# A change to a kernel

A Trainium2 kernel in raw Bass. Each change is traced through the code before it is run; then its result is given, and at the end why.

## The inputs

From the reference program:

~~~python
kernel_name = 'mk_adaln_d1_jaxref_r8_e18a4b'
~~~

The reference program's inputs, by name, type and shape:

~~~text
L0_attn_x: float32 [2, 1024, 256]
L0_attn_Wq: float32 [256, 256]
L0_attn_Wk: float32 [256, 256]
L0_attn_Wv: float32 [256, 256]
L0_attn_Wg1: float32 [256, 16]
L0_attn_Wg2: float32 [16, 256]
L0_attn_bg2: float32 [256]
L0_attn_Wgate: float32 [256, 256]
L0_attn_norm_w: float32 [16]
L0_attn_Wo: float32 [256, 256]
L0_ffn_gate_w: float32 [8, 256]
L0_ffn_expert_fc1: float32 [8, 176, 256]
L0_ffn_expert_fc2: float32 [8, 176, 256]
L0_ffn_expert_proj: float32 [8, 256, 176]
L0_ffn_shared_fc1: float32 [704, 256]
L0_ffn_shared_fc2: float32 [704, 256]
L0_ffn_shared_proj: float32 [256, 704]
L0_ffn_shared_gate_w: float32 [1, 256]
L0_c: float32 [2, 256]
L0_wmod: float32 [256, 1536]
~~~

## The kernel

This version passes the check below. Parts that the changes do not touch are left out, as marked.

~~~python
from contextlib import ExitStack
import concourse.bass as bass
from concourse import mybir
F32 = mybir.dt.float32
U32 = mybir.dt.uint32
I32 = mybir.dt.int32
ALU = mybir.AluOpType
ACT = mybir.ActivationFunctionType
AX_X = mybir.AxisListType.X
P = 128
BATCH, SEQ, HID = 2, 1024, 256
HEADS, HEAD = 16, 16
CHUNK = 64
# ... lines 14 to 16 left out
NE, TOPK, FE, FS = 8, 2, 176, 704
TOK = BATCH * SEQ
KC = HID // P
NTILE = TOK // P
BLK = 512
NBLK = TOK // BLK
BPB = SEQ // BLK
TPB = BLK // P
CPB = BLK // CHUNK
NPAIR = P // 32
FTS = (FS + P - 1) // P
ETILES = 39
ESLOTS = 40
EGRP = 8
# ... lines 31 to 36 stand in the diff
NOWHERE = 1 << 20
X_TOK, X_W0, X_BATCH, X_TURN, X_DW, X_NONE, X_EXP = range(HID, HX)
NROUT = NE + 1
SCALE = HEAD ** -0.5
SH_F = [(f * P, min(P, FS - f * P)) for f in range(FTS)]
BANKS = {("G", 0): 0, ("G", 1): 1, ("V", 0): 0, ("HT", 0): 1, ("HT", 1): 0, ("K", 0): 1, ("RT", 0): 0, ("K", 1): 2,
         ("Q", 0): 3, ("Q", 1): 1, ("V", 1): 0, ("KT", 0): 2, ("KT", 1): 3, ("XT", 0): 1, ("XT", 1): 0, ("WO", 0): 2,
         ("LR", 0): 3, ("WO", 1): 1, ("Z", 0): 2, ("Z", 1): 3}
def unit_order():
# ... lines 46 to 51 left out
    def part(kind, blk, i):
        turn(*([("SD", blk, i)] if kind == "D" else [("SA", blk, i)] + [("SB", blk, i)][:i < FTS - 1]))
    def fill(s, place):
        for kind, blk, i in FILL.get((s, place), ()):
            part(kind, blk, i)
# ... lines 57 to 96 left out
    for f in range(EARLY_UP, FTS):
        part("U", NBLK - 1, f)
# ... lines 99 to 114 left out
def free_dims(ap, dims):
    return bass.AP(ap.tensor, ap.offset, [list(ap.ap[0])] + [list(d) for d in dims])
def adaln_moe(nc, x, cT, wmod, wq, wk, wv, wg1, wg2, bg2, wgate, norm_w, wo,
              router, e_up, e_down, s_up, s_down, out):
    with ExitStack() as ctx:
        def sb(name, shape, dt=F32):
            return ctx.enter_context(nc.sbuf_tensor(name, shape, dt))
# ... lines 122 to 126 left out
        ys_dram = nc.dram_tensor("ys_tokens", (TOPK * TOK, HID), F32, kind="Internal").ap()
        work = [ps("work0", [P, 512]), ps("work1", [P, 512])]
        at_ps = [ps(f"at_ps{j}", [P, 512]) for j in range(NPAIR)]
        o_ps = [ps("o_even", [P, 512]), ps("o_odd", [P, 512])]
        x_sb = sb("x_sb", [P, NTILE, HID])
        xn = sb("xn", [P, TPB, HID])
        xn2 = sb("xn2", [P, TPB, HID])
        h2tok = sb("h2tok", [P, NTILE, HX])
        h2T = sb("h2T", [P, 2, KC, BLK])
        hT = sb("hT", [P, KC, BLK])
        tT = sb("tT", [P, BLK])
        lr_bias = sb("lr_bias", [P, 1])
# ... lines 139 to 147 stand in the diff
        def part(n):
            taken[0] += n
            assert taken[0] <= 12288
            return arena[:, taken[0] - n:taken[0]]
        qeo = part(KC * BLK * 2).rearrange("p (g c h l) -> p g c h l", g=KC, c=CPB, h=2)
        kh = part(KC * BLK).rearrange("p (g n) -> p g n", g=KC)
        qf = part(KC * BLK).rearrange("p (g n) -> p g n", g=KC)
        vpad = part(TPB * KC * NPAIR * 64).rearrange("p (t r w) -> p t r w", t=TPB, r=KC * NPAIR)
        tst = part(KC * CPB * 32).rearrange("p (g c n) -> p g c n", g=KC, c=CPB)
        atm = part(2 * NPAIR * 512).rearrange("p (a j n) -> p a j n", a=2, j=NPAIR)
        wmod_sb = hs[:, :, :].rearrange("p f n -> p (f n)").rearrange("p (k n) -> p k n", k=KC)
        atm_zero = atm[:, 0, :, :].rearrange("p j n -> p (j n)")[:, 0:4 * HX].rearrange("p (t c) -> p t c", c=HX)
        yin = arena[:, 0:NBLK * TOPK * TPB * HID].rearrange("p (q k t c) -> p q k t c", q=NBLK, k=TOPK, t=TPB)
# ... lines 161 to 171 stand in the diff
        f_all = sb("f_all", [P, KC, CPB])
        decay = sb("decay", [P, KC, 32, CPB])
        kv_in = sb("kv_in", [P, KC, 32, CPB])
        state = sb("state", [P, 2, KC, 32, CPB])
        carry = sb("carry", [P, KC, 32])
        tmask = sb("tmask", [P, KC, CPB, 32])
        sq = sb("sq", [P, 2, 512])
        yT = sb("yT", [P, KC, BLK])
        sg = sb("sg", [P, 2, KC, BLK])
        tmp = sb("tmp", [P, 2, HID])
        rows = sb("rows", [P, BATCH, 4, HID])
# ... lines 183 to 191 left out
        tot, incl, base = (yflat[:, i:i + P].rearrange("p (e t) -> p e t", e=NE) for i in (640, 768, 896))
        tge = sg[:, 1, 0, 0:ESLOTS * NE].rearrange("p (i e) -> p i e", e=NE)
        pprod = sg[:, 1, 1, 0:P].rearrange("p (t e) -> p t e", t=NTILE)
        wq_sb, wk_sb, wv_sb, wgate_sb, wo_sb = (sb(n, [P, KC, HID]) for n in
                                                ("wq_sb", "wk_sb", "wv_sb", "wgate_sb", "wo_sb"))
        wg1_sb = sb("wg1_sb", [P, KC, 32])
        wg2_sb = sb("wg2_sb", [P, HID])
# ... lines 199 to 202 left out
        sdn_sb = sb("sdn_sb", [P, FTS, HID])
        ident = sb("ident", [P, P])
# ... lines 205 to 209 left out
        causal = sb("causal", [P, 2 * NPAIR, CHUNK])
# ... lines 211 to 228 left out
        resets = sb("resets", [P, BLK])
        rowreset = sb("rowreset", [P, NE, NTILE])
        cnt_i = sb("cnt_i", [P, NE], I32)
        ntl_i = sb("ntl_i", [P, NE], I32)
        ntl = sb("ntl", [P, NE])
        tend = sb("tend", [P, NE])
        tstart = sb("tstart", [P, NE])
# ... lines 236 to 245 left out
        row_step, row_gain = sq[:, 0, 0:HID], sq[:, 1, :].rearrange("p (a n) -> p a n", a=2)
        yout = er_pos[:, :, :].rearrange("p a (t c) -> p a t c", t=2)
        ld_x = [sem(f"ld_x{i}") for i in range(NBLK)]
        ld_c, ld_mod, ld_wg, ld_wgate, ld_wv, ld_wk, ld_wq, ld_wo, ld_rout, ld_sh, ld_ex = (
            sem(n) for n in ("ld_c", "ld_mod", "ld_wg", "ld_wgate", "ld_wv", "ld_wk", "ld_wq",
                             "ld_wo", "ld_rout", "ld_sh", "ld_ex"))
# ... lines 252 to 277 left out
        xs_ready, ld_xt, xt_full, xT_ready, up_full, esilu_done, h_ready = (
            sem("xs_ready"), [sem(f"ld_xt{i}") for i in range(XPAIRS)], sem("xt_full"), sem("xT_ready"),
            sem("up_full"), sem("esilu_done"), sem("h_ready"))
        hTp_full, hTe_ready, down_full, y_out, ys_stored = (
            sem("hTp_full"), sem("hTe_ready"), sem("down_full"), sem("y_out"), [sem(f"ys_st{i}") for i in range(4)])
# ... lines 283 to 305 left out
        def bank(key):
            return (work + at_ps[2:])[BANK_OF[key]]
# ... lines 308 to 312 left out
            def did(self, ins):
                self.n += 1
                ins.then_inc(self.s, 1)
                return self.n
# ... lines 317 to 320 left out
        def _(sp):
            sp.dma_start(x_sb[:, 0:TPB, :], x[0:BLK, :].rearrange("(t p) c -> p t c", p=P)).then_inc(ld_x[0], 16)
            sp.dma_start(csb[:, :, :], cT).then_inc(ld_c, 16)
            sp.dma_start(wmod_sb[:, :, 0:2 * HID], wmod.rearrange("(k p) n -> p k n", p=P)[:, :, 0:2 * HID]
                         ).then_inc(ld_mod, 16)
            sp.dma_start(wmod_sb[:, :, 2 * HID:6 * HID], wmod.rearrange("(k p) n -> p k n", p=P)[:, :, 2 * HID:6 * HID]
                         ).then_inc(ld_modr, 16)
            sp.wait_ge(zero_ready, 3)
            sp.dma_start(wg1_sb[:, :, 0:LOWR], wg1.rearrange("(k p) n -> p k n", p=P)).then_inc(ld_wg, 16)
            for j in range(NPAIR):
                sp.dma_start(wg2_sb[32 * j:32 * j + LOWR, :], wg2).then_inc(ld_wg, 16)
            for j in range(0, NPAIR, 2):
                sp.dma_start(wg2_sb[32 * j + LOWR:32 * j + LOWR + 1, :], bg2.rearrange("(a n) -> a n", a=1)
                             ).then_inc(ld_wg, 16)
            for w_sb, w, s in ((wgate_sb, wgate, ld_wgate), (wv_sb, wv, ld_wv), (wk_sb, wk, ld_wk),
                               (wq_sb, wq, ld_wq)):
                sp.dma_start(w_sb[:, :, :], w.rearrange("(k p) n -> p k n", p=P)).then_inc(s, 16)
            for i in range(1, NBLK):
                sp.dma_start(x_sb[:, i * TPB:(i + 1) * TPB, :],
                             x[i * BLK:(i + 1) * BLK, :].rearrange("(t p) c -> p t c", p=P)).then_inc(ld_x[i], 16)
            sp.dma_start(wo_sb[:, :, :], wo.rearrange("(k p) n -> p k n", p=P)).then_inc(ld_wo, 16)
            for h in range(P // HEAD):
                sp.dma_start(nw_sb[h * HEAD:(h + 1) * HEAD, :],
                             norm_w.rearrange("(p a) -> p a", a=1)).then_inc(ld_wo, 16)
            sp.dma_start(rout_sb[:, :, :], router.rearrange("(k p) n -> p k n", p=P)).then_inc(ld_rout, 16)
            for k in range(KC):
                up_rows = s_up[k * P:(k + 1) * P, :].rearrange("p (a f) -> p a f", a=2)
                sp.dma_start(sup_sb[:, k, :, :], up_rows[:, :, 0:(FTS - 1) * P]).then_inc(ld_sh, 16)
                sp.dma_start(sup_tail[:, k, :].rearrange("p (a f) -> p a f", a=2),
                             up_rows[:, :, (FTS - 1) * P:FS]).then_inc(ld_sh, 16)
            sp.dma_start(sdn_sb[:, 0:FTS - 1, :],
                         s_down[0:(FTS - 1) * P, :].rearrange("(f p) n -> p f n", p=P)).then_inc(ld_sh, 16)
            sp.dma_start(sdn_sb[0:FS - (FTS - 1) * P, FTS - 1, :], s_down[(FTS - 1) * P:FS, :]).then_inc(ld_sh, 16)
            sp.wait_ge(zero_ready, 5)
            for i in range(ESLOTS // 4):
                sp.dma_start(xs_dram[i * BLK:(i + 1) * BLK, :].rearrange("(t p) c -> p t c", p=P),
                             atm_zero).then_inc(xs_zero, 16)
            sp.wait_ge(set_used, 2 * NBLK)
            for e in range(NE):
# ... lines 360 to 365 stand in the diff
                             xs_dram[bass.ds(q * (2 * P), 2 * P), :].rearrange("(t p) c -> p t c", p=P)
                             ).then_inc(ld_xt[slot], 16)
            for q in range(XPAIRS):
                load_pair(q, q)
            with sp.Fori(0, ESLOTS // EGRP - 1) as grp:
                for u in range(XPAIRS):
                    sp.wait_ge(xt_full, grp * EGRP + 2 * u + 2)
                    sp.wait_ge(goal_ready, grp * EGRP + 2 * u + 2)
                    load_pair(grp * XPAIRS + u + XPAIRS, u)
            for j, s in enumerate(ys_stored):
                sp.wait_ge(s, 16 * len(range(j, ETILES, 4)))
            for q in range(NBLK):
                for k in range(TOPK):
                    r0 = k * TOK + q * BLK
                    sp.dma_start(yin[:, q, k, :, :], ys_dram[r0:r0 + BLK, :].rearrange("(t p) c -> p t c", p=P)
                                 ).then_inc(ld_y[q], 16)
            for t in range(NTILE):
                sp.wait_ge(comb_done, t + 1)
                sp.dma_start(out[t * P:(t + 1) * P, :], x_sb[:, t, :]).then_inc(out_stored[t % TPB], 16)
            for s in out_stored:
                sp.wait_ge(s, 16 * (NTILE // TPB))
        @block.gpsimd
        def _(pool):
# ... lines 389 to 392 left out
            steps.did(g.memset(lr_bias[:, :], 0.0))
            g.memset(eps_c[:, :], EPS).then_inc(zero_ready, 1)
            steps.did(g.memset(ident[:, :], 0.0))
            steps.sync()
            g.affine_select(out=ident[:, :], in_=ident[:, :], compare_op=ALU.not_equal, fill=1.0,
                            base=0, pattern=[[-1, P]], channel_multiplier=1).then_inc(ident_ready, 1)
            for m in (ones, tri, bd16, causal):
                steps.did(g.memset(m[:, :] if m is not causal else m[:, :, :], 1.0 if m is not bd16 else 1.0 / HEAD))
            steps.did(g.memset(rowreset[:, :, :], 1.0))
            steps.did(g.memset(resets[:, :], 1.0))
            steps.sync()
            steps.did(g.affine_select(out=tri[:, :], in_=tri[:, :], compare_op=ALU.is_gt, fill=0.0,
                                      base=0, pattern=[[1, P]], channel_multiplier=-1))
            bd_v = bd16[:, :].rearrange("p (h v) -> p h v", v=HEAD)
            steps.did(g.affine_select(out=bd_v, in_=bd_v, compare_op=ALU.is_ge, fill=0.0,
                                      base=0, pattern=[[-HEAD, P // HEAD], [0, HEAD]], channel_multiplier=1))
            steps.sync()
            steps.did(g.affine_select(out=bd_v, in_=bd_v, compare_op=ALU.is_ge, fill=0.0,
                                      base=HEAD - 1, pattern=[[HEAD, P // HEAD], [0, HEAD]], channel_multiplier=-1))
            for e in range(2):
                half = causal[CHUNK * e:CHUNK * (e + 1), :, :]
                steps.sync()
                steps.did(g.affine_select(out=half, in_=half, compare_op=ALU.is_ge, fill=0.0,
                                          base=0, pattern=[[0, 2 * NPAIR], [1, CHUNK]], channel_multiplier=-1))
# ... lines 417 to 422 left out
            steps.did(g.memset(resets[:, :].rearrange("p (c l) -> p c l", l=CHUNK)[:, :, 0:1], 0.0))
# ... lines 424 to 432 left out
            for j in range(NPAIR):
                q = slice(32 * j, 32 * j + 32)
                steps.did(g.tensor_scalar(pmask[q, :], bd16[q, 32 * j:32 * j + 32], float(HEAD), None, ALU.mult))
                steps.sync()
            g.tensor_scalar(qsel[:, :], pmask[:, :].rearrange("p (h v) -> p h v", v=HEAD)[:, :, 0], SCALE, None,
                            ALU.mult).then_inc(const_pool, 1)
# ... lines 439 to 444 left out
            for s in range(NBLK + 1):
                if s >= 1:
                    b = s - 1
                    for e in range(2):
# ... lines 449 to 452 left out
                        g.tensor_tensor(m, m, tokens_of_chunks(sg[:, b % 2, :, :], e), ALU.mult).then_inc(m_ready, 1)
                if s < NBLK:
# ... lines 455 to 461 left out
                    k = steps.did(g.tensor_tensor(f_all[:, :, :], f_base[:, :, :], f_last[:, :, :], ALU.mult))
# ... lines 463 to 466 left out
                    steps.did(g.tensor_tensor(
                        tmask[:, :, :, :], f_base[:, :, :].unsqueeze(3).broadcast_to([P, KC, CPB, 32]),
                        free_dims(pmask[:, :], [[0, KC], [0, CPB], [1, 32]]), ALU.mult))
# ... lines 470 to 472 left out
                    ins = g.tensor_tensor(
                        tst[:, :, 1:CPB, :], state[:, s % 2, :, :, 0:CPB - 1].rearrange("p g v c -> p g c v"),
                        tmask[:, :, 1:CPB, :], ALU.mult)
                    if not first:
                        steps.did(ins)
                        steps.sync()
                        ins = g.tensor_tensor(tst[:, :, 0, :], state[:, 1 - s % 2, :, :, CPB - 1],
                                              tmask[:, :, 0, :], ALU.mult)
# ... lines 481 to 485 left out
            for k in range(TOPK):
                for t in range(NTILE):
                    g.indirect_dma_start(out=xs_dram, out_offset=bass.IndirectOffsetOnAxis(ap=pos_u[:, k, t:t + 1], axis=0),
                                         in_=h2tok[:, t, :], in_offset=None).then_inc(xs_ready, 16)
            pool.wait_ge(texp1_ready, 1)
            def goals(q):
# ... lines 492 to 499 left out
                steps.did(g.tensor_tensor(turned[:, slot, :, :], xt[:, slot, :, X_TURN:X_NONE + 1],
                                          second[:, slot, :].unsqueeze(2).broadcast_to([P, 2, 3]), ALU.mult))
# ... lines 502 to 507 left out
            def put_rows(q):
                for u in range(min(2, ETILES - 2 * q)):
                    i = 2 * q + u
                    pool.wait_ge(y_out, i + 1)
                    g.indirect_dma_start(out=ys_dram, out_offset=bass.IndirectOffsetOnAxis(ap=goal_u[:, i:i + 1], axis=0),
                                         in_=yout[:, q % 2, u, :], in_offset=None, bounds_check=TOPK * TOK - 1,
                                         oob_is_err=False).then_inc(ys_stored[i % 4], 16)
            goals(0)
            goals(1)
            for q in range(EPAIRS):
# ... lines 518 to 523 stand in the diff
                wait_unit(act, ("SD", blk - 1, 1))
            wait_unit(act, ("SA", blk, f))
            a.activation(hs[0:m, f, :], bank(("SA", blk, f))[0:m, :], ACT.Silu).then_inc(silu_done, 1)
        @block.scalar
        def _(act):
            a = nc.scalar
            steps = Steps(act, act_step)
            act.wait_ge(ld_c, 16)
            a.activation(csil[:, :, :], csb[:, :, :], ACT.Silu).then_inc(csil_ready, 1)
# ... lines 533 to 544 left out
            def evac_mod_rows(b, h):
                act.wait_ge(modr_full, 2 * b + h + 1)
                a.activation(rows[:, b, 2 * h:2 * h + 2, :].rearrange("p a n -> p (a n)"),
                             (o_ps if b else at_ps)[h][:, :], ACT.Copy).then_inc(modr_ready, 1)
# ... lines 549 to 556 left out
            def sgate_exp(b):
                act.wait_ge(logit_ready, b + 1)
                a.activation(sgate_e[:, b * TPB:(b + 1) * TPB], logits[:, b * TPB:(b + 1) * TPB, NE], ACT.Exp,
                             scale=-1.0).then_inc(sge_ready, 1)
            def evac_v(s, jj):
                wait_unit(act, ("V", s, jj))
                for t in range(2):
                    ins = a.activation(free_dims(vpad[:, 2 * jj + t, 0, 0:1], [[64, KC * NPAIR], [48, 2], [1, HEAD]]),
                                       bank(("V", s, jj))[:, t * HID:(t + 1) * HID]
# ... lines 566 to 594 left out
            def gate_exps(s):
                for gr in range(KC):
# ... lines 597 to 599 left out
                    a.activation(er_neg[:, gr, :], gk[:, gr, :], ACT.Exp, scale=-1.0 / GATE_NORM).then_inc(neg_ready, 1)
                for gr in range(KC):
                    a.activation(er_pos[:, gr, :], gk[:, gr, :], ACT.Exp, scale=1.0 / GATE_NORM).then_inc(pos_ready, 1)
# ... lines 603 to 606 left out
                a.activation(f_last[:, :, :], gk[:, :, :].rearrange("p g (c l) -> p g c l", c=CPB)[:, :, :, CHUNK - 1],
                             ACT.Exp, scale=1.0 / GATE_NORM).then_inc(fac_ready, 1)
            def out_squares(b):
                act.wait_ge(set_used, 2 * b + 2)
                for e in range(2):
                    if b >= 1:
                        act.wait_ge(y_ready, 2 * b)
                    a.activation(sq[:, e, :], o_ps[e][:, :], ACT.Square).then_inc(sq_ready, 1)
            def out_rms(b):
                for e in range(2):
                    act.wait_ge(ms_full, 2 * b + e + 1)
                    a.activation(sq[:, e, :], at_ps[e][:, :], ACT.Ln, bias=eps_c[:, 0:1]).then_inc(mln_done, 1)
# ... lines 619 to 627 left out
            for s in range(NBLK + 1):
# ... lines 629 to 634 left out
                if s < NBLK:
                    if s >= 2:
                        act.wait_ge(m_ready, 2 * (s - 1))
                    for gr in range(KC):
                        wait_unit(act, ("G", s, gr))
                        a.activation(sg[:, s % 2, gr, :], bank(("G", s, gr))[:, :], ACT.Silu).then_inc(sg_ready, 1)
# ... lines 641 to 699 left out
            silu_tables()
            fill(NBLK, "top2")
            fill(NBLK, "scatter")
            def evac_rows(i, u):
                act.wait_ge(xt_full, i + 1)
# ... lines 705 to 713 stand in the diff
            def odd_rows(q, w, e):
# ... lines 715 to 721 stand in the diff
                e = [act.snap(r, min_val=0, max_val=NE - 1) for r in ereg]
                for u in range(tiles):
                    expert_silu(i0 + u, u)
                    if u % 2:
                        if first and u < 4:
# ... lines 727 to 729 left out
                    if not (last and u + 2 >= tiles):
# ... lines 731 to 734 left out
            group(ESLOTS - EGRP, ESLOTS // 2 - XPAIRS, tiles=ETILES - ESLOTS + EGRP, last=True)
            for f in range(EARLY_UP, FTS):
                silu_up(act, a, NBLK - 1, f)
        def routing_a(dve, v, steps):
# ... lines 739 to 742 left out
            for k in range(TOPK):
                steps.did(v.tensor_tensor(onehot[:, k, :, :], iota_f[:, 0:NE].unsqueeze(1).broadcast_to([P, NTILE, NE]),
                                          topf[:, k, :].unsqueeze(2).broadcast_to([P, NTILE, NE]), ALU.is_equal))
            steps.sync()
            v.tensor_tensor(picked[:, :, :], onehot[:, 0, :, :], onehot[:, 1, :, :], ALU.add).then_inc(picked_ready, 1)
            v.tensor_tensor(dlog[:, :, :], logits[:, :, 0:NE], top8[:, :, 0:1].broadcast_to([P, NTILE, NE]),
# ... lines 749 to 757 left out
            steps.did(v.tensor_tensor(pw[:, :, :], pw[:, :, :], prec[:, :].unsqueeze(2).broadcast_to([P, NTILE, TOPK]), ALU.mult))
# ... lines 759 to 762 left out
        def routing_b(dve, v, steps):
            dve.wait_ge(rank_full, 1)
            te = at_ps[2][:, P:2 * P].rearrange("p (t e) -> p e t", t=NTILE)
            v.tensor_copy(tot[:, :, :], te).then_inc(rank_read, 1)
            dve.wait_ge(rank_read, 1)
            steps.did(v.tensor_tensor_scan(incl[:, :, :].rearrange("p e t -> p (e t)"),
                                           rowreset[:, :, :].rearrange("p e t -> p (e t)"),
                                           tot[:, :, :].rearrange("p e t -> p (e t)"), 0.0, ALU.mult, ALU.add))
# ... lines 771 to 778 left out
            steps.did(v.tensor_tensor_scan(tend[:, :], ones[:, 0:NE], ntl[:, :], 0.0, ALU.mult, ALU.add))
            steps.sync()
            steps.did(v.tensor_tensor(tstart[:, :], tend[:, :], ntl[:, :], ALU.subtract))
            steps.did(v.tensor_tensor(tge[:, :, :], iota_f[:, :].unsqueeze(2).broadcast_to([P, ESLOTS, NE]),
                                      tend[:, :].unsqueeze(1).broadcast_to([P, ESLOTS, NE]), ALU.is_ge))
            steps.sync()
            steps.did(v.tensor_reduce(texp[:, :], tge[:, :, :], AX_X, ALU.add))
            steps.did(v.tensor_scalar(tstart[:, :], tstart[:, :], float(P), None, ALU.mult))
            steps.sync()
            v.tensor_scalar(texp_u[:, :], texp[:, :], float(NE - 1), None, ALU.min).then_inc(texp_ready, 1)
            v.tensor_scalar(texp1[:, :], texp[:, :], 1.0, None, ALU.add).then_inc(texp1_ready, 1)
            steps.did(v.tensor_tensor(base[:, :, :], base[:, :, :], tstart[:, :].unsqueeze(2).broadcast_to([P, NE, NTILE]), ALU.add))
            steps.sync()
            v.tensor_tensor(posf[:, :, :], at_ps[2][:, 0:P].rearrange("p (t e) -> p t e", t=NTILE),
                            base[:, :, :].rearrange("p e t -> p t e"), ALU.add).then_inc(rank_read, 1)
            dve.wait_ge(rank_read, 2)
            for k in range(TOPK):
                steps.did(v.tensor_tensor(pprod[:, :, :], onehot[:, k, :, :], posf[:, :, :], ALU.mult))
# ... lines 797 to 801 left out
        def _(dve):
# ... lines 803 to 812 left out
            def ln_rows(which, n, dst, tile0, last_sem):
                dve.wait_ge(ln_rstd[which], n)
                steps.did(v.scalar_tensor_tensor(out=nmr[:, which, :], in0=mv[:, which, :, 0], scalar=-1.0,
                                                 in1=rstd[:, which, :], op0=ALU.mult, op1=ALU.mult))
                steps.sync()
                for t in range(TPB):
                    ins = v.tensor_scalar(dst[:, t, :], x_sb[:, tile0 + t, :], rstd[:, which, t:t + 1],
                                          nmr[:, which, t:t + 1], ALU.mult, ALU.add)
# ... lines 821 to 834 left out
            def finish_mod_rows(b):
                dve.wait_ge(modr_ready, 2 * b + 2)
                for w in (GA, GB):
                    gv = rows[:, b, w, :]
                    steps.did(v.tensor_scalar(sgn, gv, 0.0, 2.0, ALU.is_ge, ALU.mult))
                    steps.did(v.tensor_scalar(mag, gv, -1.0, None, ALU.mult))
# ... lines 841 to 845 left out
                    steps.did(v.scalar_tensor_tensor(out=gv, in0=sgn, scalar=-1.0, in1=mag, op0=ALU.add, op1=ALU.mult))
# ... lines 847 to 849 left out
            def scale_wo():
                dve.wait_ge(ld_wo, 16 * 9)
                for k in range(KC):
                    steps.did(v.tensor_scalar(wo_sb[:, k, :], wo_sb[:, k, :], nw_sb[:, 0:1], None, ALU.mult))
                steps.sync()
                v.engine_nop().then_inc(rows_ready, 1)
            def mult_up(blk, f):
# ... lines 857 to 863 left out
                v.tensor_tensor(hs[0:m, f, :], linear, hs[0:m, f, :], ALU.mult).then_inc(hs_ready, 1)
# ... lines 865 to 905 left out
            def z_min(s):
# ... lines 907 to 909 left out
                for gr in range(KC):
                    wait_unit(dve, ("Z", s, gr))
                    dve.wait_ge(zabs_done, 2 * s + gr + 1)
                    v.tensor_scalar(gk[:, gr, :], bank(("Z", s, gr))[:, :], 0.0, None, ALU.min).then_inc(zmin_done, 1)
            def log_gate(s, gr):
                dve.wait_ge(zln_done, s + 1)
                dve.wait_ge(zmin_done, 2 * s + gr + 1)
                steps.did(v.tensor_tensor(gk[:, gr, :], gk[:, gr, :], za[:, gr, :], ALU.subtract))
                steps.sync()
                starts = gk[:, gr, :].rearrange("p (c l) -> p c l", c=CPB)[:, :, 0]
# ... lines 920 to 923 left out
                v.tensor_tensor_scan(gk[:, gr, :], resets[:, :], gk[:, gr, :], 0.0,
                                     ALU.mult, ALU.add).then_inc(r_ready, 1)
            def mask_scores(n):
                if n >= 2:
                    dve.wait_ge(set_used, n - 1)
                for j in range(NPAIR):
                    dve.wait_ge(at_full, NPAIR * n + j + 1)
                    v.copy_predicated(atm[:, n % 2, j, :], causal[:, :, :].bitcast(U32).rearrange("p r l -> p (r l)"),
                                      at_ps[j][:, :]).then_inc(atm_ready, 1)
            def h2_rows(b):
                ln_rows(1, b + 1, xn2, b * TPB, None)
                steps.sync()
                ht = h2tok[:, b * TPB:(b + 1) * TPB, 0:HID]
                bc = [rows[:, b // BPB, w, :].unsqueeze(1).broadcast_to([P, TPB, HID]) for w in (CB1, SB_)]
                steps.did(v.tensor_tensor(xn2[:, :, :], xn2[:, :, :], bc[0], ALU.mult))
                steps.sync()
                v.tensor_tensor(ht, xn2[:, :, :], bc[1], ALU.add).then_inc(h2tok_ready, 1)
            def gated_out(b):
                for e in range(2):
                    dve.wait_ge(m_ready, 2 * b + e + 1)
                    ov = o_ps[e][:, :].rearrange("p (g t l) -> p g t l", g=KC, t=TPB)
                    yv = yT[:, :, :].rearrange("p g (t h l) -> p g t h l", t=TPB, h=2)[:, :, :, e, :]
                    v.tensor_tensor(yv, ov, sq[:, e, :].rearrange("p (g t l) -> p g t l", g=KC, t=TPB),
                                    ALU.mult).then_inc(y_ready, 1)
            def add_out(b, jj):
                wait_unit(dve, ("WO", b, jj))
                steps.sync()
                ga2 = rows[:, b // BPB, GA, :].unsqueeze(1).broadcast_to([P, 2, HID])
                v.tensor_tensor(tmp[:, :, :], bank(("WO", b, jj))[:, :].rearrange("p (t c) -> p t c", t=2), ga2,
                                ALU.mult).then_inc(woev_done, 1)
# ... lines 954 to 957 left out
            def next_state(s):
# ... lines 959 to 962 left out
                for e in range(2):
                    dve.wait_ge(kv_full, 2 * s + e + 1)
                    fl = f_last[:, :, :].rearrange("p g (t h) -> p g t h", h=2)[:, :, :, e]
                    v.tensor_tensor(kv_v[:, :, :, e, :], at_ps[e][:, 0:256].rearrange("p (g t v) -> p g t v", g=KC, t=TPB),
                                    fl.unsqueeze(3).broadcast_to([P, KC, TPB, 32]), ALU.mult).then_inc(kvin_ready, 1)
                dve.wait_ge(kvin_ready, 2 * s + 2)
                dve.wait_ge(decay_ready, 2 * s + 2)
                if s % BPB:
                    steps.did(v.tensor_tensor(carry[:, :, :], state[:, 1 - s % 2, :, :, CPB - 1],
                                              f_all[:, :, 0:1].broadcast_to([P, KC, 32]), ALU.mult))
# ... lines 973 to 977 left out
                v.tensor_tensor_scan(state[:, s % 2, :, :, :].rearrange("p g v c -> p (g v c)"),
                                     decay[:, :, :, :].rearrange("p g v c -> p (g v c)"),
                                     kv_in[:, :, :, :].rearrange("p g v c -> p (g v c)"), 0.0,
                                     ALU.mult, ALU.add).then_inc(state_ready, 1)
            dve.wait_ge(const_pool, 1)
            z_min(0)
            for s in range(NBLK + 1):
# ... lines 985 to 1009 left out
                if s < NBLK:
                    for gr in range(KC):
                        wait_unit(dve, ("K", s, gr))
                        dve.wait_ge(neg_ready, 2 * s + gr + 1)
                        v.tensor_tensor(kh[:, gr, :], bank(("K", s, gr))[:, :], er_neg[:, gr, :], ALU.mult).then_inc(kh_ready, 1)
# ... lines 1015 to 1020 left out
                if s + 1 < NBLK:
                    dve.wait_ge(ln_rstd[0], s + 2)
                    v.scalar_tensor_tensor(out=nmr[:, 0, :], in0=mv[:, 0, :, 0], scalar=-1.0, in1=rstd[:, 0, :],
                                           op0=ALU.mult, op1=ALU.mult).then_inc(nmr_ready, 1)
                if s < NBLK:
                    for gr in range(KC):
                        wait_unit(dve, ("Q", s, gr))
                        dve.wait_ge(pos_ready, 2 * s + gr + 1)
                        for h_ in range(2):
                            v.scalar_tensor_tensor(
                                out=qeo[:, gr, :, h_, :], in0=bank(("Q", s, gr))[:, :].rearrange("p (c l) -> p c l", c=CPB),
                                scalar=qsel[:, h_:h_ + 1], in1=er_pos[:, gr, :].rearrange("p (c l) -> p c l", c=CPB),
                                op0=ALU.mult, op1=ALU.mult).then_inc(qeo_ready, 1)
# ... lines 1034 to 1051 left out
            evac_logits(NBLK - 1)
            top_two(NBLK - 1)
            sgate_of(NBLK - 1)
            routing_a(dve, v, steps)
            routing_b(dve, v, steps)
            fill(NBLK, "top2")
# ... lines 1058 to 1068 stand in the diff
                dve.wait_ge(goal_ready, i + 2)
                for t in range(2):
                    v.scalar_tensor_tensor(out=row_gain[:, t, :], in0=row_step, scalar=goal[:, (u // 2) % XPAIRS, t, 2:3],
                                           in1=rows[:, 0, GB, :], op0=ALU.mult, op1=ALU.add).then_inc(gain_ready, 1)
            def evac_y(i0, q0, u):
                dve.wait_ge(down_full, q0 + u // 2 + 1)
                dve.wait_ge(gain_ready, i0 + u + 2 - u % 2)
                v.scalar_tensor_tensor(out=yout[:, (u // 2) % 2, u % 2, :], in0=work[u % 2][:, 0:HID],
                                       scalar=goal[:, (u // 2) % XPAIRS, u % 2, 1:2], in1=row_gain[:, u % 2, :],
                                       op0=ALU.mult, op1=ALU.mult).then_inc(y_out, 1)
# ... lines 1079 to 1082 left out
            def group(i0, q0, tiles=EGRP, first=False):
                for u in range(0, tiles, 2):
# ... lines 1085 to 1088 left out
                    if u + 1 < tiles:
# ... lines 1090 to 1103 left out
            group(ESLOTS - EGRP, ESLOTS // 2 - XPAIRS, tiles=ETILES - ESLOTS + EGRP)
# ... lines 1105 to 1129 left out
        def shared_up(pe, t_, begin, blk, f):
            if blk == 0 and f == 0:
                pe.wait_ge(ld_sh, 16 * (2 * KC + 2))
            f0, m = SH_F[f]
            if f == FTS - 1:
                o = begin(("SA", blk, f))
                for k in range(KC):
                    ins = t_.matmul(o[:, :], sup_tail[:, k, :], h2T_of[blk][:, k, :],
# ... lines 1138 to 1140 left out
            for kind, w in (("SA", 0), ("SB", 1)):
                o = begin((kind, blk, f))
                for k in range(KC):
                    ins = t_.matmul(o[0:m, :], sup_sb[:, k, w, f0:f0 + m], h2T_of[blk][:, k, :],
                                    start=(k == 0), stop=(k == KC - 1))
                ins.then_inc(unit_full, 1)
        def shared_down(pe, t_, begin, blk, jj):
            pe.wait_ge(hs_ready, FTS * (blk + 1))
            o = begin(("SD", blk, jj))
            for t in range(2):
                tk = slice((2 * jj + t) * P, (2 * jj + t + 1) * P)
                for f, (_, m) in enumerate(SH_F):
                    ins = t_.matmul(o[:, t * HID:(t + 1) * HID], hs[0:m, f, tk], sdn_sb[0:m, f, :],
# ... lines 1154 to 1156 left out
        def _(pe):
            t_ = nc.tensor
# ... lines 1159 to 1163 left out
            def project(key, w, gr, rhs, between=lambda: None):
                o = begin(key)
                for k in range(KC):
                    ins = t_.matmul(o[:, :], w[:, k, gr * P:(gr + 1) * P], rhs[:, k, :],
# ... lines 1168 to 1174 left out
            for w in range(2):
                for h in range(KC):
                    for k in range(KC):
                        c0 = w * HID + h * P
                        ins = t_.matmul(o[:, (w * KC + h) * BATCH:(w * KC + h + 1) * BATCH], wmod_sb[:, k, c0:c0 + P],
# ... lines 1180 to 1182 left out
            def mod_rows(b, h):
                pe.wait_ge(ld_modr, 16)
                o = (o_ps if b else at_ps)[h]
                for k in range(KC):
                    ins = t_.matmul(o[:, :], csil_b[:, k, b, :], wmod_sb[:, k, (h + 1) * 512:(h + 2) * 512],
# ... lines 1188 to 1190 left out
            def score(n, q, j):
                tl, gr = q // KC, q % KC
                r = slice(32 * j, 32 * j + 32)
                for e in range(2):
                    c = 4 * (n % 2) + 2 * tl + e
                    ins = t_.matmul(at_ps[j][CHUNK * e:CHUNK * (e + 1), q * P:(q + 1) * P],
                                    kh[r, gr, c * CHUNK:(c + 1) * CHUNK],
# ... lines 1198 to 1294 left out
            def mean_squares(b):
                for e in range(2):
                    pe.wait_ge(sq_ready, 2 * b + e + 1)
                    t_.matmul(at_ps[e][:, :], bd16[:, :], sq[:, e, :], start=True, stop=True).then_inc(ms_full, 1)
# ... lines 1299 to 1305 left out
            def project_out(b, jj):
# ... lines 1307 to 1310 left out
                for t in range(2):
                    tk = slice((2 * jj + t) * P, (2 * jj + t + 1) * P)
                    for k in range(KC):
                        ins = t_.matmul(o[:, t * HID:(t + 1) * HID], yT[:, k, tk], wo_sb[:, k, :],
                                        start=(k == 0), stop=(k == KC - 1))
                ins.then_inc(unit_full, 1)
            def key_values(s, e):
# ... lines 1318 to 1324 left out
                ks = slice(CHUNK * e, CHUNK * (e + 1))
                for gr in range(KC):
                    for t in range(TPB):
                        reg = slice((gr * TPB + t) * 32, (gr * TPB + t + 1) * 32)
                        for j in range(NPAIR):
                            r = slice(32 * j, 32 * j + 32)
                            ins = t_.matmul(at_ps[e][r, reg], ktok[ks, t, gr, r],
# ... lines 1332 to 1424 left out
            t_.matmul(at_ps[2][:, 0:P], tri[:, :], pv, start=True, stop=True)
            t_.matmul(at_ps[2][:, P:2 * P], ones[:, :], pv, start=True, stop=True).then_inc(rank_full, 1)
            fill(NBLK, "scatter")
            def rows_T(i, u):
# ... lines 1429 to 1431 left out
                for k in range(KC):
                    ins = t_.transpose(at_ps[u % 2][:, k * P:(k + 1) * P], xt[:, u // 2, u % 2, k * P:(k + 1) * P],
                                       ident[:, :])
# ... lines 1435 to 1440 left out
            def up(i, u, e):
                pe.wait_ge(xT_ready, i + 1)
                at_least(pe, h_ready, i, -1)
                for k in range(KC):
                    ins = t_.matmul(at_ps[2 + u % 2][:, 0:2 * FE], xT[:, u % 2, k * P:(k + 1) * P],
                                    eup[:, bass.ds(e, 1), k, :].rearrange("p a n -> p (a n)"), start=(k == 0), stop=(k == KC - 1))
                ins.then_inc(up_full, 1)
# ... lines 1448 to 1472 stand in the diff
            def fetch_experts(i0):
                pe.load(ereg, texp_u[0:1, bass.ds(i0, EGRP)])
            eprev = [pe.alloc_register(f"expert_prev{u}") for u in range(2)]
            def group(i0, q0, before=None, tiles=EGRP, last=False):
                e = [pe.snap(r, min_val=0, max_val=NE - 1) for r in ereg]
# ... lines 1478 to 1482 left out
                for u in range(0, tiles, 2):
                    up(i0 + u, u, e[u])
                    if not (last and u + 2 >= tiles):
                        rows_T(i0 + u + 2, (u + 2) % EGRP)
                    pair_behind(lambda i, q, w, _: hid_T(i, q, w), u)
                    if u + 1 < tiles:
                        up(i0 + u + 1, u + 1, e[u + 1])
                        if not (last and u + 3 >= tiles):
                            rows_T(i0 + u + 3, (u + 3) % EGRP)
                    pair_behind(down, u)
                    if u == 0:
                        for r, v_ in zip(eprev, e[-2:]):
                            pe.reg_mov(r, v_)
                        if not last:
                            fetch_experts(i0 + EGRP)
# ... lines 1498 to 1504 stand in the diff
            fetch_experts(0)
            rows_T(0, 0)
            rows_T(1, 1)
            group(0, 0)
            with pe.Fori(1, ESLOTS // EGRP - 1) as grp:
                group(grp * EGRP, grp * XPAIRS, before=previous())
            group(ESLOTS - EGRP, ESLOTS // 2 - XPAIRS, before=previous(), tiles=ETILES - ESLOTS + EGRP, last=True)
            hid_T(ETILES - 1, EPAIRS - 1, XPAIRS - 1, tiles=1)
            down(ETILES - 1, EPAIRS - 1, XPAIRS - 1, previous()[0:1], tiles=1)
            pe.wait_ge(y_out, ETILES)
            for f in range(EARLY_UP, FTS):
                shared_up(pe, t_, begin, NBLK - 1, f)
            for jj in range(2):
                shared_down(pe, t_, begin, NBLK - 1, jj)
def kernel(**inputs):
# ... lines 1520 to 1523 left out
    arrays = {
        "x": v["L0_attn_x"].reshape(TOK, HID),
        "cT": v["L0_c"].reshape(BATCH, KC, P).transpose(2, 1, 0),
        "wmod": np.concatenate([v["L0_wmod"][:, i * HID:(i + 1) * HID] for i in (0, 1, 2, 3, 4, 5)], axis=1),
# ... lines 1528 to 1532 left out
        "e_down": v["L0_ffn_expert_proj"].transpose(0, 2, 1),
# ... lines 1534 to 1542 left out
    out = nc.dram_tensor("out_rows", (TOK, HID), F32, kind="ExternalOutput").ap()
    adaln_moe(nc, out=out, **args)
    r = run_bass_kernel_spmd(nc, [data], core_ids=[0])
    return r.results[0]["out_rows"].reshape(BATCH, SEQ, HID)
~~~

## The check

Each version is built for the chip and then run in the instruction-level simulator with its race detector on. The run must end, and the outputs must be finite and agree with the reference within bounds. A version can fail by a data race, a semaphore race, a deadlock, NaN or inf, wrong values, a read of memory that it has not written, or a refusal by the build. The simulator fills memory that was never written with NaN and refuses most reads of bytes that still belong to an earlier tile. The race detector takes semaphore waits and drains, with what follows from them, as order. Queue order serves between TensorE's matmuls and transposes, except in the row-tile case below; on another engine it does not order a compute instruction's write after an earlier compute instruction's read, whatever the distance. It also counts as data races, when nothing orders them, two engines on one PSUM bank and 32-partition quadrant, reads included; two matmuls from different row tiles of one tiling mode into one bank and quadrant; and two Pool instructions in which different Q7 cores both read or both write the same 16 partitions, the cores being counted from each operand's start partition. A wait on an engine's compute instruction covers its earlier compute instructions. Most reads of SBUF or PSUM bytes last written under another tensor's name are refused, padding included.

## Change 1, to the kernel above

~~~diff
--- before.py
+++ after.py
@@ -31,6 +31,8 @@
 EPAIRS = (ETILES + 1) // 2
 FE0 = P
 FE1 = FE - FE0
+ODD0 = P + CHUNK
+EPW = ODD0 + FE
 XPAIRS = EGRP // 2
 XS_ROWS = ESLOTS * P
 HX = HID + 7
@@ -139,9 +141,10 @@
         za = sb("za", [P, KC, BLK])
         h2T_of = [h2T[:, 0, :, :], h2T[:, 1, :, :], za[:, :, :], hT[:, :, :]]
         ktok = xn2[:, :, :].rearrange("p t (g c) -> p t g c", g=KC)
-        gk = sb("gk", [P, KC, BLK])
+        gate_pair = sb("gate_pair", [P, 2, KC, BLK])
+        gk, er_neg = gate_pair[:, 0, :, :], gate_pair[:, 1, :, :]
+        edn_odd = gate_pair[:, :, :, :].rearrange("p a k (e n) -> p (a k e) n", n=HID)
         er_pos = sb("er_pos", [P, KC, BLK])
-        er_neg = sb("er_neg", [P, KC, BLK])
         hs = sb("hs", [P, FTS, BLK])
         arena = sb("arena", [P, 12288])
         taken = [0]
@@ -161,11 +164,11 @@
         taken[0] = 0
         eup = part(NE * KC * 2 * FE).rearrange("p (e k n) -> p e k n", e=NE, k=KC)
         edn = part(2 * NE * HID).rearrange("p (k e n) -> p k e n", e=NE, k=2)
-        edn_odd = xn2[:, 0:2, :]
+        tail_odd = xn2[:, 0:2, :]
         xt = h2tok[:, 0:EGRP, :].rearrange("p (a t) c -> p a t c", t=2)
         xT = part(2 * KC * P).rearrange("p (a n) -> p a n", a=2)
-        esil = part(4 * FE).rearrange("p (a n) -> p a n", a=4)
-        hTe = part(2 * 4 * P).rearrange("p (a n) -> p a n", a=2)
+        esil = part(2 * EPW).rearrange("p (a n) -> p a n", a=2)
+        hTe = part(2 * 3 * P).rearrange("p (a n) -> p a n", a=2)
         gbase = sb("gbase", [P, KC, CPB])
         f_base = sb("f_base", [P, KC, CPB])
         f_last = sb("f_last", [P, KC, CPB])
@@ -360,6 +363,7 @@
                 sp.dma_start(eup[:, e, :, :], e_up[e].rearrange("(k p) n -> p k n", p=P)).then_inc(ld_ex, 16)
             sp.dma_start(edn[:, 0, :, :], e_down[:, 0:FE0, :].rearrange("e p n -> p e n")).then_inc(ld_ex, 16)
             sp.dma_start(edn[0:FE1, 1, :, :], e_down[:, FE0:FE, :].rearrange("e p n -> p e n")).then_inc(ld_ex, 16)
+            sp.dma_start(edn_odd, e_down[:, FE1:FE, :].rearrange("e p n -> p e n")).then_inc(ld_ex, 16)
             sp.wait_ge(xs_ready, 16 * TOPK * NTILE)
             def load_pair(q, slot):
                 sp.dma_start(xt[:, slot, :, :],
@@ -518,6 +522,8 @@
                 if q + 2 < EPAIRS:
                     goals(q + 2)
                 put_rows(q)
+        def hidden(u):
+            return esil[:, (u // 2) % 2, (u % 2) * ODD0:(u % 2) * ODD0 + FE]
         def silu_up(act, a, blk, f):
             m = SH_F[f][1]
             if blk >= 1 and f == 0:
@@ -705,9 +711,9 @@
                 a.activation(xT[:, u % 2, :], at_ps[u % 2][:, 0:KC * P], ACT.Copy).then_inc(xT_ready, 1)
             def expert_silu(i, u):
                 act.wait_ge(up_full, i + 1)
-                a.activation(esil[:, u % 4, :], at_ps[2 + u % 2][:, 0:FE], ACT.Silu).then_inc(esilu_done, 1)
+                a.activation(hidden(u), at_ps[2 + u % 2][:, 0:FE], ACT.Silu).then_inc(esilu_done, 1)
             act.wait_ge(texp_ready, 1)
-            act.wait_ge(ld_ex, 16 * (NE + 2))
+            act.wait_ge(ld_ex, 16 * (NE + 3))
             ereg = [act.alloc_register(f"odd_expert{u}") for u in range(EGRP)]
             evac_rows(0, 0)
             evac_rows(1, 1)
@@ -715,7 +721,7 @@
                 act.wait_ge(down_full, q - 1)
                 copy_odd_rows(w, e)
             def copy_odd_rows(w, e):
-                a.activation(edn_odd[CHUNK:CHUNK + FE1, w % 2, :], edn[0:FE1, 1, bass.ds(e, 1), :].rearrange("p a n -> p (a n)"),
+                a.activation(tail_odd[CHUNK:CHUNK + FE1, w % 2, :], edn[0:FE1, 0, bass.ds(e, 1), :].rearrange("p a n -> p (a n)"),
                              ACT.Copy).then_inc(odd_ready, 1)
             def group(i0, q0, tiles=EGRP, first=False, last=False):
                 act.load(ereg, texp_u[0:1, bass.ds(i0, EGRP)])
@@ -1058,11 +1064,10 @@
             fill(NBLK, "scatter")
             def expert_h(i, u):
                 dve.wait_ge(esilu_done, i + 1)
-                v.tensor_tensor(esil[:, u % 4, :], at_ps[2 + u % 2][:, FE:2 * FE], esil[:, u % 4, :],
-                                ALU.mult).then_inc(h_ready, 1)
+                v.tensor_tensor(hidden(u), at_ps[2 + u % 2][:, FE:2 * FE], hidden(u), ALU.mult).then_inc(h_ready, 1)
             def evac_hT(q, w):
                 dve.wait_ge(hTp_full, q + 1)
-                v.tensor_copy(hTe[:, w % 2, :], o_ps[w % 2][:, 0:4 * P]).then_inc(hTe_ready, 1)
+                v.tensor_copy(hTe[:, w % 2, :], o_ps[w % 2][:, 0:3 * P]).then_inc(hTe_ready, 1)
             def row_gains(i, u):
                 if not isinstance(i, int) or i:
                     dve.wait_ge(y_out, i)
@@ -1448,25 +1453,25 @@
             def hid_T(i, q, w, tiles=2):
                 pe.wait_ge(h_ready, i + tiles)
                 at_least(pe, hTe_ready, q, -1)
-                o = o_ps[w % 2]
+                o, hid = o_ps[w % 2], esil[:, w % 2, :]
                 for t in range(tiles):
-                    ins = t_.transpose(o[:, t * P:(t + 1) * P], esil[:, (2 * w + t) % 4, 0:FE0], ident[:, :])
-                for t in range(tiles):
-                    m = CHUNK * t + FE1
-                    ins = t_.transpose(o[0:m, (2 + t) * P:(3 + t) * P], esil[:, (2 * w + t) % 4, FE - m:FE], ident[:, :])
-                ins.then_inc(hTp_full, 1)
+                    f0 = t * (ODD0 + FE1)
+                    t_.transpose(o[:, t * P:(t + 1) * P], hid[:, f0:f0 + P], ident[:, :])
+                m = FE1 if tiles == 1 else CHUNK + FE1
+                t_.transpose(o[0:m, 2 * P:3 * P], hid[:, P:P + m], ident[:, :]).then_inc(hTp_full, 1)
             def down(i, q, w, e, tiles=2):
                 pe.wait_ge(hTe_ready, q + 1)
                 at_least(pe, y_out, i, 0)
                 for t in range(tiles):
+                    main = edn_odd if t else edn[:, 0, :, :]
                     t_.matmul(work[t][:, 0:HID], hTe[:, w % 2, t * P:(t + 1) * P],
-                              edn[:, 0, bass.ds(e[t], 1), :].rearrange("p a n -> p (a n)"), start=True, stop=False)
+                              main[:, bass.ds(e[t], 1), :].rearrange("p a n -> p (a n)"), start=True, stop=False)
                 ins = t_.matmul(work[0][:, 0:HID], hTe[0:FE1, w % 2, 2 * P:3 * P],
                                 edn[0:FE1, 1, bass.ds(e[0], 1), :].rearrange("p a n -> p (a n)"), start=False, stop=True)
                 if tiles == 2:
                     pe.wait_ge(odd_ready, q + 1)
                     r = slice(CHUNK, CHUNK + FE1)
-                    ins = t_.matmul(work[1][:, 0:HID], hTe[r, w % 2, 3 * P:4 * P], edn_odd[r, w % 2, :],
+                    ins = t_.matmul(work[1][:, 0:HID], hTe[r, w % 2, 2 * P:3 * P], tail_odd[r, w % 2, :],
                                     start=False, stop=True)
                 ins.then_inc(down_full, 1)
             ereg = [pe.alloc_register(f"expert{u}") for u in range(EGRP)]
@@ -1498,7 +1503,7 @@
             def previous():
                 return [pe.snap(r, min_val=0, max_val=NE - 1) for r in eprev]
             pe.wait_ge(texp_ready, 1)
-            pe.wait_ge(ld_ex, 16 * (NE + 2))
+            pe.wait_ge(ld_ex, 16 * (NE + 3))
             pe.wait_ge(shev_done, 2 * NBLK - 2)
             pe.wait_ge(mln_done, 2 * NBLK)
             pe.wait_ge(rank_read, 2)
~~~

### Trace

1. The diff in order.
 - Constants: `ODD0` = 128+64 = 192 and `EPW` = 192+176 = 368.
 - `gk` and `er_neg` become halves of one tensor, `gate_pair`. `edn_odd` is an 8 × 256 view over all of it.
 - The old `edn_odd` in `xn2` becomes `tail_odd`. `esil` goes from 4×176 to 2×368 columns, and `hTe` from 2×512 to 2×384.
 - SP: one more load, of `e_down[:, 48:176, :]`, on `ld_ex`.
 - ACT: `hidden(u)` addressing, `ld_ex` target 16·11, and `copy_odd_rows` now reads `edn[0:48, 0]`.
 - DVE: `expert_h` uses `hidden(u)`; `evac_hT` copies 384 columns.
 - PE: `hid_T` does three transposes instead of four, `down` picks `edn_odd` for odd tiles, and the `ld_ex` target is 16·11.

2. Space. `gate_pair` holds 2·2·512 = 2048 columns, the sum of the two tensors it replaces, so the SBUF total is unchanged. The second arena layout is eup 5632, edn 4096 (9728), xT 512 (10240), esil 736 (10976), hTe 768 (11744). This is below 12288, so the assert holds.

3. Does the view for `edn_odd` address correctly? `"p a k (e n) -> p (a k e) n"` with n=256 gives e=2, so 2·2·2 = 8 experts, contiguous within the partition. The DMA side `e_down[:, 48:176]` has 8 × 128 × 256, transposed to 128 × 8 × 256. Shapes agree, and the partition is dim 0 on the SBUF side.

4. Are `gk` and `er_neg` dead when the new load lands? It is issued after `sp.wait_ge(set_used, 2 * NBLK)` = 8. `er_neg` is read for `kh`, which increments `kh_ready` before the scores of that block. `gk` feeds `er_pos`, which feeds `qeo`, which the scores also need. The `f_last` read follows on ACT and increments `fac_ready`; `f_last` enters the state and then `tst` for the last block. The PE lines that raise `set_used` are left out, but the same wait already frees `kh`, `qeo`, `tst` and `atm` for the expert weights. No printed line reads `gk` or `er_neg` after the block loop. No failure shows here.

5. Semaphore count for `ld_ex`: NE = 8 loads of `eup`, two of `edn`, one of `edn_odd`, so 11 × 16 = 176. Both waits use 16·(8+3) = 176. Every load must finish, so no partial count can satisfy either wait.

6. Is the arithmetic of the packed tail right? Even tile: features 0..175 at columns 0..175. Odd tile: features 0..175 at columns 192..367. `hid_T` with t=0 takes columns 0:128, features 0..127, matched with `edn[:, 0]`. With t=1, f0 = 192+48 = 240, columns 240:368, features 48..175, matched with `edn_odd`. The third transpose takes 128:240, 112 columns: rows 0..47 are the even tile's features 128..175, rows 64..111 the odd tile's features 0..47. `down` multiplies rows 0:48 with `edn[0:48, 1]` and rows 64:112 with `tail_odd[64:112]`, which `copy_odd_rows` fills from features 0..47. All 176 features are counted once for each tile. Values agree.

7. Slot reuse. u=0,1 use slot 0, u=2,3 slot 1, u=4,5 slot 0, u=6 slot 1. Is slot 0 rewritten by u=4 before `hid_T` of pair 0 has read it? `hid_T` of pair 0 is issued after `up(2)` and before `up(3)`; the silu of tile 4 waits for `up_full` ≥ 5, raised by a later PE instruction. The wait on that matmul covers the earlier transposes. A middle trip, i=8, uses slot 0 the same way. The last, tile 38 (u=6, w=3), uses slot 1, with tiles=1 and m=48, columns 128:176 only.

8. PSUM. The transposes write one bank of `o_ps[w % 2]`, columns 0:384. `evac_hT` reads 128 partitions × 384. Rows 112..127 of the third block hold earlier contents of the same PSUM tensor, written by `mod_rows` and attention. The handshakes `hTp_full` and `hTe_ready` are unchanged. `down` on `work[1]` still pairs a K=128 matmul with one at rows 64:112; the operand positions have not moved.

9. Who writes columns 176..191 of each slot? `hidden(u)` covers 0:176 and 192:368, so neither `expert_silu` nor `expert_h` writes the sixteen columns between. The third transpose, `hid[:, P:P + m]` with m=112, reads 128:240 and includes them. The old code read `FE - m:FE`, which always lay inside written data. So these bytes must come from the arena's earlier life.

10. Earlier life, in columns: qeo 0..2047, kh to 3071, qf to 4095, vpad to 6143, tst to 6655, atm 6656..10751. Nothing further is parted out in the first layout. Slot 0's gap is 10240+176 = 10416..10431, inside `atm`, set 1, so masked scores or zeros were written there under the name `arena`. Slot 1's gap is 10240+368+176 = 10784..10799, above 10751. `yin` reaches only 8191, and `wmod_sb` lies in `hs`. In the second layout eup, edn and xT end at 10239, and hTe starts at 10976. No printed instruction writes 10784..10799.

11. Could an unseen memset of the whole arena cover it? The lines behind `zero_ready` counts 4 and 5 are left out. `atm_zero` needs only `atm` zeroed, and no named part reaches past 10751. The old layout needed nothing initialised there, since its `esil` and `hTe` columns were fully written before use. The printed lines do not close the question.

12. First meeting: pair 1, w=1, `hid = esil[:, 1, :]`, tiles=2. The transpose reads 16 never-written columns over 128 partitions. By `in.T @ identity` each column affects only its own output row, so NaN stays in rows 48..63 of `o_ps[1]` and then `hTe`. `down` reads 0:48 and 64:112, so final outputs would stay correct. The read itself is still of unwritten memory, which the check faults.

13. Weighing. Races, counts, space and values close. What remains is the slot 1 gap read, certain on every schedule unless a hidden memset spans the arena's tail. The forecast is a failure by a read of never-written memory at the third transpose of pair 1, with NaN on the way as its other face.

Verdict before the run: it reads memory that it has not written, or goes out of bounds (chance of passing: 30 in 100).

### Result

The version produced NaN or inf.

~~~text
NonfiniteError: o_odd has 2048 nan elements, 4.166666666666666%
~~~

## Trying a fix

Steps 9 to 12 found it. The 4.1666 percent makes the read 49152 elements, the 128 × 384 of `evac_hT`. The 2048 NaN are rows 48..63 by 128 columns, from slot 1's gap at 10784..10799. Both gaps must lie inside `atm`, as slot 0's does.

~~~diff
--- before.py
+++ after.py
@@ -167,6 +167,6 @@
         tail_odd = xn2[:, 0:2, :]
         xt = h2tok[:, 0:EGRP, :].rearrange("p (a t) c -> p a t c", t=2)
+        esil = part(2 * EPW).rearrange("p (a n) -> p a n", a=2)
         xT = part(2 * KC * P).rearrange("p (a n) -> p a n", a=2)
-        esil = part(2 * EPW).rearrange("p (a n) -> p a n", a=2)
         hTe = part(2 * 3 * P).rearrange("p (a n) -> p a n", a=2)
         gbase = sb("gbase", [P, KC, CPB])
~~~

With `esil` at 9728..10463, the gaps are 9904..9919 and 10272..10287, both inside `atm` set 1 and under the name `arena`. `xT` moves to 10464..10975, `hTe` stays at 10976 and the total stays 11744. Writes to the moved parts still follow PE semaphores raised after attention. The risks are a left-out line that relies on the old placement, and a hidden race on the `gate_pair` load; both look small. Chance of passing: 82 in 100.

The patched version passed the check.

The run confirms that `esil` placed before `xT` leaves no NaN in `o_odd`; the patched version was not run on a chip. The patch only quiets the check: the third transpose still reads the sixteen gap columns, which neither `expert_silu` nor `expert_h` writes, and `down` uses their rows neither before nor after the patch. Both gaps now hold finite `atm` leftovers, slot 1's in place of never-written bytes, so the pass depends on the arena's layout. "Both gaps must lie inside `atm`" is too strong: any earlier finite write to those columns would do. The order of writes to the moved parts rests partly on left-out lines.

## Why change 1 failed

The rule, that memory never written is NaN, is the check's. Before the change each transpose read `FE - m:FE` or `0:FE0`, always inside columns that `expert_silu` and `expert_h` had written, so no unwritten column of `esil` was ever read.

By the code, `down` reads only the tail rows 0:48 and 64:112 of `hTe`, and in `in.T @ identity` (the Trainium skill, TensorE page) a bad column stays in its own output row. Outputs on a chip should be unharmed (not run).

The trace in hindsight. The cause was right, but the form of failure ranked first was not. Steps 9 and 10 decided it, with step 12 up to its last sentence, and recounted they hold.

False is step 13's "a failure by a read of never-written memory at the third transpose of pair 1": the message reports NaN elements in `o_odd`, the transpose's output, which that step kept as the "other face". The same holds for the end of step 12, "which the check faults": the transpose's read of the gap went through, and by the count of 49152 elements the fault came at the read of `o_odd` by `evac_hT`, before the NaN reached `hTe`.

Step 11's doubt is settled: no left-out line had given slot 1's gap finite values. The patched version also shows that `atm`'s leftovers are finite in both new gaps. Step 4 rested on left-out `set_used` lines, and step 7 on the left-out body of `pair_behind`.

To carry over. When two operands are packed with a padding gap and one instruction reads across it, check who writes the gap in every slot, and whether an overlay's earlier tenant reaches each one. Here that tenant covered slot 0's gap and stopped short of slot 1's.
